# A change to a kernel

A Trainium2 kernel in raw Bass. Each change is traced through the code before it is run; then its result is given, and at the end why.

## The inputs

From the reference program:

~~~python
kernel_name = 'mk_pixart_seq_d2_seqx_r8_9e6ca7'
~~~

The reference program's inputs, by name, type and shape:

~~~text
x: float32 [4, 256, 128]
cond_1024: float32 [4, 128]
ctx_1024: float32 [4, 512, 128]
L0_xcond_ln_gamma: float32 [128]
L0_xcond_ln_beta: float32 [128]
L0_xcond_Wq: float32 [128, 128]
L0_xcond_Wk: float32 [128, 128]
L0_xcond_Wv: float32 [128, 128]
L0_xcond_router_W: float32 [384, 3]
L0_xcond_router_b: float32 [3]
L0_xcond_e_w1: float32 [3, 384, 256]
L0_xcond_e_b1: float32 [3, 256]
L0_xcond_e_w2: float32 [3, 256, 128]
L0_xcond_e_b2: float32 [3, 128]
L0_xcond_gate_w1: float32 [384, 128]
L0_xcond_gate_b1: float32 [128]
L0_xcond_gate_w2: float32 [128, 128]
L0_xcond_gate_b2: float32 [128]
L0_xcond_out_w: float32 [128, 128]
L0_xcond_out_b: float32 [128]
L1_xcond_Wq: float32 [128, 128]
L1_xcond_bq: float32 [128]
L1_xcond_Wkv: float32 [128, 256]
L1_xcond_bkv: float32 [256]
L1_xcond_Wp: float32 [128, 128]
L1_xcond_bp: float32 [128]
L1_xcond_Wss_q: float32 [128, 256]
L1_xcond_bss_q: float32 [256]
L1_xcond_Wss_kv: float32 [128, 256]
L1_xcond_bss_kv: float32 [256]
~~~

## The kernel

This version passes the check below. Parts that the changes do not touch are left out, as marked.

~~~python
from contextlib import ExitStack
import concourse.bass as bass
from concourse import mybir
F32 = mybir.dt.float32
BF16 = mybir.dt.bfloat16
ACT = mybir.ActivationFunctionType
ALU = mybir.AluOpType
AX_X = mybir.AxisListType.X
P = 128
B = 4
T, TC = 256, 2
S, SC = 512, 4
E, RC = 3, 2
NH, DH = 16, 8
GH = 4
NG = NH // GH
PV_EARLY, PV_SILU, PV_PARTS, PV_W2T, PV_ALL = 1, 3, 9, 10, 11
QT = 32
NZ = E * RC + 1
NP = 3
KR = NP * NP * DH
EPS = 1e-5
SCALE0 = float(P) ** -0.5
SCALE1 = float(DH) ** -0.5
R_B1, R_GB1, R_BQ, R_BK, R_BV, R_SSQ, R_SSK, R_COND, R_EB2, R_OB, R_GB2, R_BP = 0, 6, 7, 8, 9, 10, 12, 14, 18, 21, 22, 23
NR = 24
R_GAMMA, R_BETA = 0, 1
NBZ = NZ + 1
C_EB = B * NBZ
C_GB = C_EB + E
C_BO = C_GB + 1
NCB = C_BO + 1
NADA = 4
FRONT = ["ctxT", "nxT", "qm", "s0_0", "s0_1", "p0T_0", "p0T_1", "pc"]
BACK = ["hkvT", "lgT", "kproj", "vproj", "hid_0", "hid_1", "hid_2", "hid_3", "eo_0", "eo_1", "xqT", "qproj"]
MHALF = NG * (GH * TC + 1) // 2
NU = 2 * NH
FRONT_STAGES = ["start", "ctxT", "nxT", "qm", "s0", "p0T", "pc"]
BACK_STAGES = ["hkvT", "lgT", "kproj", "vproj", "route", "hid_0", "hid_1", "act_0", "hid_2", "act_1", "hid_3",
               "act_2", "act_3", "eo", "x1", "xqT", "qproj"]
BY_SCALARE = ["ctxT", "nxT", "p0T_0", "pc", "hkvT", "vproj"]
def maxima_of_groups(g):
    first, second = [("tile", (g, k)) for k in range(GH * TC)], [("tile", (g + 1, k)) for k in range(GH * TC)]
    return first + second[:1] + [("rows", g)] + second[1:] + [("rows", g + 1)]
MAXIMA = maxima_of_groups(0) + maxima_of_groups(2)
def merged(*lists):
    keyed = [((n + 0.5) / len(items), m, n, item) for m, items in enumerate(lists) for n, item in enumerate(items)]
    return [item for _, _, _, item in sorted(keyed, key=lambda k: k[:3])]
def schedule():
    heads = []
    for u in range(NU):
        heads.append(("this", "unit", u))
        if u % (2 * GH) == 1 and u > 1:
            heads.append(("this", "pv", u // (2 * GH) - 1))
    heads.append(("this", "pv", NG - 1))
    front = [("ahead", "stage", name) for name in FRONT_STAGES]
    back = [("next", "stage", name) for name in BACK_STAGES]
    late_maxima = [("this", *m) for m in maxima_of_groups(2)]
    early_maxima = [("next", *m) for m in maxima_of_groups(0)]
    after = [("this", "after", n) for n in range(4)]
    return ([("this", "values", 0), ("ahead", "load", 0), ("next", "load_x", 0)]
            + merged(back, heads[:CUT], late_maxima) + [("next", "k_rows", 0), ("next", "q_rows", 0)]
            + merged(front, heads[CUT:]) + merged(early_maxima, after)
            + [("next", "resid", 0), ("this", "store", 0)])
CUT = 22
ORDER = schedule()
FIRST = [("ahead", "load", 0), ("ahead", "stage", "start"), ("ahead", "stage", "ctxT"), ("ahead", "prep", 1),
         ("ahead", "stage", "nxT"), ("ahead", "prep", 2), ("ahead", "stage", "qm"), ("ahead", "stage", "s0"),
         ("ahead", "prep", 3), ("ahead", "stage", "p0T"), ("ahead", "prep", 4), ("ahead", "stage", "pc"),
         ("ahead", "prep", 5), ("ahead", "prep", 6), ("ahead", "prep", 7)]
def of(*whose):
    return [o for o in ORDER if o[0] in whose]
def walk(shares, order, this, following, ahead):
    for whose, kind, which in order:
        if kind in shares:
            shares[kind]({"this": this, "next": following, "ahead": ahead}[whose], which)
HIDDEN = [f"hid_{k}" for k in range(4)]
ACTIVATED = [f"act_{k}" for k in range(4)]
def turn_of(name):
    if name in FRONT:
        return 2, len(FRONT), FRONT.index(name)
    k = BACK.index(name)
    return k % 2, len(BACK) // 2, k // 2
CREDIT = 16
class Chain:
    def __init__(self, eng, sem, per):
        self.eng, self.sem, self.per = eng, sem, per
    def begin(self, b):
        self.base, self.n = b * self.per, 0
    def step(self, ins):
        self.n += 1
        ins.then_inc(self.sem, 1)
    def link(self, ins):
        self.step(ins)
        self.wait()
    def wait(self):
        self.eng.wait_ge(self.sem, self.base + self.n)
    def end(self):
        assert self.n == self.per, (self.n, self.per)
def build(nc, a, out):
    with ExitStack() as ctx:
        def sb(name, shape, dt=F32):
            return ctx.enter_context(nc.sbuf_tensor(name, shape, dt))
        def sem(name):
            return ctx.enter_context(nc.semaphore(name))
# ... lines 106 to 135 left out
        bias_t = sb("bias_t", [NP * NCB, P], BF16)
        bias_rows = sb("bias_rows", [NP, NCB, P], BF16)
        bias_cur = sb("bias_cur", [NP, NBZ, P], BF16)
        ident = sb("ident", [P, P])
        identb = sb("identb", [P, P], BF16)
# ... lines 141 to 179 left out
        resid = sb("resid", [P, TC, P])
# ... lines 181 to 198 left out
        mx = sb("mx", [P, TC, NH])
        mr = sb("mr", [P, 2, TC, GH])
        mparts = sb("mparts", [P, TC, NP, GH], BF16)
        mT = sb("mT", [NP * GH, 2, T], BF16)
        ps = ctx.enter_context(nc.psum_tensor("ps", [P, 8, 512], F32))
        SB, XB, OB, BB, FB = 0, 2, 4, (5, 7), 6
        q_scr = nc.dram_tensor("q_scr", (NP, DH, NH, T), BF16, kind="Internal").ap()
        k_scr = nc.dram_tensor("k_scr", (DH, NP, NH, S), BF16, kind="Internal").ap()
# ... lines 207 to 211 left out
        s_brows = sem("s_brows")
        s_gw2h = sem("s_gw2h")
        s_bcur = sem("s_bcur")
# ... lines 215 to 254 left out
        s_xf = [sem("s_xf0"), sem("s_xf1")]
        s_xd = [sem("s_xd0"), sem("s_xd1")]
        s_mp = sem("s_mp")
        s_mrow = [sem("s_mrow0"), sem("s_mrow1")]
        s_cv = sem("s_cv")
# ... lines 260 to 267 left out
        s_tick = sem("s_tick")
        free_again = [*s_done, s_o, s_od, s_pe, s_y, s_x1, s_kscr, s_qscr, *s_st, s_sc, *s_xd, *s_mrow, s_res, s_vt, s_out, s_pd]
        NWALL = 14
        ST_DMAS = 2 * NP
        def need(eng, s, value, hold=False):
            if isinstance(value, int) and value <= 0:
                return
            if s in free_again:
                value = value + CREDIT
            eng.wait_ge(s, value)
            if hold:
                eng.sem_inc(s_tick, 1)
        def full(eng, b, name, hold=False):
            q, per, k = turn_of(name)
            need(eng, s_full[q], b * per + k + 1, hold)
        def done(eng, b, name, hold=False):
            q, per, k = turn_of(name)
            need(eng, s_done[q], b * per + k + 1, hold)
        def room(eng, b, name):
            q, per, k = turn_of(name)
            need(eng, s_done[q], b * per + k)
        def bank(name):
            q, _, _ = turn_of(name)
            return ps[:, FB if q == 2 else BB[q], :]
        def filled(name, ins):
            ins.then_inc(s_full[turn_of(name)[0]], 1)
        def emptied(name, ins):
            ins.then_inc(s_done[turn_of(name)[0]], 1)
        def chunks(name):
            return bank(name).rearrange("p (c t) -> p c t", c=SC)
        def ada_col(k):
            return cur[:, k:k + 1]
        LEAVING = {
            "ctxT": (ctxT[:], bank("ctxT"), None, None),
# ... lines 302 to 306 left out
            "hkvT": (xkvT[:], bank("hkvT"), ada_col(2), ada_col(3)),
            "kproj": (kf[:], bank("kproj"), None, cols[:, R_BK:R_BK + 1]),
            "vproj": (vst[:].rearrange("p c d -> p (c d)"), bank("vproj"), None, None),
            "xqT": (xqT[:], bank("xqT")[:, 0:T], ada_col(0), ada_col(1)),
        }
        block = ctx.enter_context(nc.Block())
        @block.sync
        def _(sp):
            def v(name, r):
                return a[name].rearrange("(r d) -> r d", r=r)
            def at(t, b):
                return t[b:b + 1] if isinstance(b, int) else t[bass.ds(b, 1)]
            def waits(*pairs):
                for s, x in pairs:
                    need(sp, s, x, hold=not isinstance(x, int))
            def load(b, _):
                q, per, k = turn_of("pc")
                waits((s_done[q], (b - 1) * per + k + 1))
                sp.dma_start(x_sb[:], at(a["x"].rearrange("b (c p) d -> b p c d", p=P), b)).then_inc(s_x, 16)
                sp.dma_start(c_sb[:], at(a["ctx_1024"].rearrange("b (c p) d -> b p c d", p=P), b)).then_inc(s_c, 16)
            def load_x(b, _):
                waits((s_x1, b))
                sp.dma_start(x_again[:], at(a["x"].rearrange("b (c p) d -> b p c d", p=P), b)).then_inc(s_xa, 16)
            def k_rows(b, _):
                waits((s_kp, b + 1), (s_st[0], b * ST_DMAS * 16), (s_st[1], b * ST_DMAS * 16))
                for i in range(NP):
                    sp.dma_start(k_scr[:, i, :, :].rearrange("d h t -> h d t"), kp[:, i, :]).then_inc(s_kscr, 16)
            def q_rows(b, _):
                waits((s_qp, b + 1))
                for i in range(NP):
                    sp.dma_start(q_scr[i].rearrange("d h t -> h d t"), qp[:, i, :]).then_inc(s_qscr, 16)
                for half in range(2):
                    h0, h1 = half * NH // 2, (half + 1) * NH // 2
                    waits((s_kscr, (b + 1) * NP * 16), (s_qscr, (b + 1) * NP * 16), (s_sc, (b - 1) * NU + 2 * h1))
                    for i in range(NP):
                        r = slice(i * NP * DH, (i + 1) * NP * DH)
                        sp.dma_start(k_st[r, h0:h1, :], k_scr[:, :, h0:h1, :]).then_inc(s_st[half], 16)
                        sp.dma_start(q_st[r, h0:h1, :],
                                     q_scr[i, :, h0:h1, :].rearrange("d h t -> d (h t)").unsqueeze(1)
                                     .to_broadcast([DH, NP, NH // 2 * T])).then_inc(s_st[half], 16)
            def rows(b, g):
                m = MAXIMA.index(("rows", g))
                waits((s_xd[m % 2], b * MHALF + m // 2 + 1), (s_sc, (b - 1) * NU + 2 * GH * (g + 1)))
                sp.dma_start(q_st[KR:KR + NP, g * GH:(g + 1) * GH, :], mT[:, g % 2, :]).then_inc(s_mrow[g % 2], 16)
            def store(b, _):
                waits((s_y, b + 1))
                sp.dma_start(at(out.rearrange("b (c p) d -> b p c d", p=P), b), y_sb[:]).then_inc(s_out, 16)
            shares = dict(load=load, load_x=load_x, k_rows=k_rows, q_rows=q_rows, rows=rows, store=store)
            load(0, 0)
            for k, name in ((R_GAMMA, "L0_xcond_ln_gamma"), (R_BETA, "L0_xcond_ln_beta")):
                sp.dma_start(early_rows[k:k + 1, :], v(name, 1)).then_inc(s_early, 16)
            for i, name in enumerate(("L0_xcond_Wq", "L0_xcond_Wk", "L0_xcond_Wv")):
                sp.dma_start(w_qkv[:, i, :], a[name]).then_inc(s_early, 16)
            for k in (1, 2, 0):
                sp.dma_start(w1[:, k, :, :], a["L0_xcond_e_w1"].rearrange("e (k c) r -> k c e r", k=3)[k])\
                    .then_inc(s_wall, 16)
            sp.dma_start(gw1[:], a["L0_xcond_gate_w1"].rearrange("(k c) r -> c k r", k=3)).then_inc(s_wall, 16)
            sp.dma_start(rw[:], a["L0_xcond_router_W"].rearrange("(k c) r -> c k r", k=3)).then_inc(s_wall, 16)
            sp.dma_start(w2[:], a["L0_xcond_e_w2"].rearrange("e (k r) h -> r (e k) h", k=RC)).then_inc(s_wall, 16)
            sp.dma_start(vec_rows[R_B1:R_B1 + E * RC, :],
                         a["L0_xcond_e_b1"].rearrange("e (k r) -> (e k) r", k=RC)).then_inc(s_rows, 16)
            for r, n, name in ((R_GB1, 1, "L0_xcond_gate_b1"), (R_BQ, 1, "L1_xcond_bq"), (R_BK, 2, "L1_xcond_bkv"),
                               (R_SSQ, 2, "L1_xcond_bss_q"), (R_SSK, 2, "L1_xcond_bss_kv"),
                               (R_OB, 1, "L0_xcond_out_b"), (R_GB2, 1, "L0_xcond_gate_b2"), (R_BP, 1, "L1_xcond_bp")):
                sp.dma_start(vec_rows[r:r + n, :], v(name, n)).then_inc(s_rows, 16)
            sp.dma_start(vec_rows[R_COND:R_COND + B, :], a["cond_1024"]).then_inc(s_rows, 16)
            sp.dma_start(vec_rows[R_EB2:R_EB2 + E, :], a["L0_xcond_e_b2"]).then_inc(s_rows, 16)
            for t, name in ((ow, "L0_xcond_out_w"), (wssq, "L1_xcond_Wss_q"), (wssk, "L1_xcond_Wss_kv"),
                            (wp1, "L1_xcond_Wp"), (gw2, "L0_xcond_gate_w2"), (wq1, "L1_xcond_Wq"),
                            (wkv1, "L1_xcond_Wkv")):
                sp.dma_start(t[:], a[name]).then_inc(s_wall, 16)
            sp.dma_start(rb[:], v("L0_xcond_router_b", E)).then_inc(s_wall, 16)
            sp.wait_ge(s_const, 1)
            sp.wait_ge(s_zero, 1)
            sp.dma_start(k_st[KR:KR + NP, :, :], onesb[:]).then_inc(s_ones, 16)
            sp.wait_ge(s_pv, PV_ALL)
            sp.dma_start(bias_rows[:], bias_t[:]).then_inc(s_brows, 16)
            walk(shares, of("next", "ahead"), None, 0, 1)
            with sp.Fori(0, B - 2) as i:
                walk(shares, ORDER, i, i + 1, i + 2)
            walk(shares, of("this", "next"), B - 2, B - 1, None)
            walk(shares, of("this"), B - 1, None, None)
            need(sp, s_out, 16 * B)
        @block.gpsimd
        def _(pool):
            own = Chain(pool, s_cg, 5)
            def stage(b, name):
                if name == "start":
                    need(pool, s_var_a, b + 1)
                    nc.gpsimd.tensor_tensor(rstd[:], ve[:], mhalf[:], ALU.pow).then_inc(s_rstd_a, 1)
                elif name == "hkvT":
                    own.begin(b)
                    at_b = slice(b * NBZ, (b + 1) * NBZ) if isinstance(b, int) else bass.ds(b * NBZ, NBZ)
                    if isinstance(b, int) and b == 0:
                        pool.wait_ge(s_brows, 16)
                    nc.gpsimd.tensor_copy(bias_cur[:], bias_rows[:, at_b, :]).then_inc(s_bcur, 1)
                elif name == "kproj":
                    need(pool, s_kscr, b * NP * 16, hold=True)
                    done(pool, b, "kproj", hold=True)
                    own.link(nc.gpsimd.tensor_copy(kp[:, 0, :], kf[:]))
                    own.link(nc.gpsimd.tensor_tensor(kr[:, 0, :], kf[:], kp[:, 0, :], ALU.subtract))
                    pool.sem_inc(s_tick, 1)
                    own.link(nc.gpsimd.tensor_copy(kp[:, 1, :], kr[:, 0, :]))
                    own.link(nc.gpsimd.tensor_tensor(kr[:, 1, :], kr[:, 0, :], kp[:, 1, :], ALU.subtract))
                    pool.sem_inc(s_tick, 1)
                    nc.gpsimd.tensor_copy(kp[:, 2, :], kr[:, 1, :]).then_inc(s_kp, 1)
                elif name == "x1":
                    need(pool, s_var_b, b + 1)
                    own.step(nc.gpsimd.tensor_tensor(rstd1[:], ve1[:], mhalf[:, 0:TC], ALU.pow))
                    own.wait()
                    pool.sem_inc(s_rstd_b, 1)
            def residual(b, _):
                need(pool, s_y, b, hold=True)
                nc.gpsimd.tensor_copy(resid[:], x1[:]).then_inc(s_res, 1)
                own.end()
            def values(b, _):
                done(pool, b, "vproj", hold=True)
                need(pool, s_o, NG * b, hold=True)
                nc.gpsimd.tensor_copy(vtile[:, :, :, 0:DH], vst[:].rearrange("p c (h d) -> p c h d", h=NH))\
                    .then_inc(s_vt, 1)
            def prep(_, n):
                if n == 7:
                    pool.wait_ge(s_wall, 16 * NWALL)
                    nc.gpsimd.tensor_scalar(gw2h[:], gw2[:], 0.5, None, ALU.mult).then_inc(s_gw2h, 1)
            shares = dict(stage=stage, resid=residual, values=values, prep=prep)
            for s in free_again:
                pool.sem_inc(s, CREDIT)
            nc.gpsimd.memset(ident[:], 0.0).then_inc(s_cc, 1)
            pool.wait_ge(s_cc, 1)
            nc.gpsimd.affine_select(out=ident[:], in_=ident[:], compare_op=ALU.not_equal, fill=1.0, base=0,
                                    pattern=[[-1, P]], channel_multiplier=1).then_inc(s_ident, 1)
            nc.gpsimd.memset(biases[:], 0.0)
            nc.gpsimd.memset(onesb[:], 1.0)
            nc.gpsimd.memset(mhalf[:], -0.5)
            nc.gpsimd.memset(vtile[:], 0.0).then_inc(s_cc, 1)
            pool.wait_ge(s_cc, 2)
            pool.wait_ge(s_ident, 1)
            nc.gpsimd.tensor_copy(identb[:], ident[:])
            nc.gpsimd.memset(vtile[:, :, :, DH:DH + 1], 1.0).then_inc(s_const, 1)
            walk(shares, FIRST, None, None, 0)
            walk(shares, of("next", "ahead"), None, 0, 1)
            with pool.Fori(0, B - 2) as i:
                walk(shares, ORDER, i, i + 1, i + 2)
            walk(shares, of("this", "next"), B - 2, B - 1, None)
            walk(shares, of("this"), B - 1, None, None)
        @block.scalar
        def _(act):
            def stage(b, name):
                for leaving in ([name] if name in LEAVING else ["p0T_0", "p0T_1"] if name == "p0T" else []):
                    if leaving in BY_SCALARE:
                        to, source, scale, bias = LEAVING[leaving]
# ... lines 458 to 462 left out
                        if name == "vproj":
                            need(act, s_vt, b, hold=True)
                        if scale is None and bias is None:
                            emptied(leaving, nc.scalar.copy(to, source))
                        else:
                            emptied(leaving, nc.scalar.activation(to, source, ACT.Identity, bias=bias,
                                                                  scale=1.0 if scale is None else scale))
                if name == "s0":
                    for t in range(TC):
# ... lines 472 to 474 left out
                elif name in HIDDEN:
                    k = HIDDEN.index(name)
                    n = min(2, NZ - 2 * k)
                    full(act, b, name)
# ... lines 479 to 483 left out
                elif name == "eo":
                    for t in range(TC):
                        full(act, b, f"eo_{t}")
                        nc.scalar.activation(tg[:, t, :], bank(f"eo_{t}")[:, E * P:], ACT.Tanh, scale=0.5)\
                            .then_inc(s_tg, 1)
            def unit(b, u):
                h, half = divmod(u, 2)
                g, j = divmod(h, GH)
                if u % (2 * GH) == 0:
                    need(act, s_o, NG * b + g - 1, hold=True)
                need(act, s_sc, NU * b + u + 1)
                nc.scalar.activation(probs[:, g % 2, j, half * 2 * T:(half + 1) * 2 * T], ps[:, SB + u % 2, :],
                                     ACT.Exp).then_inc(s_pe, 1)
            shares = dict(stage=stage, unit=unit)
            def prep(_, n):
                if n == 5:
                    nc.scalar.memzero(k_st[64:P, :, :].rearrange("p h t -> p (h t)").bitcast(F32))
                    nc.scalar.memzero(q_st[64:P, :, :].rearrange("p h t -> p (h t)").bitcast(F32))\
                        .then_inc(s_zero, 1)
                elif n == 4:
                    act.wait_ge(s_pp, 4)
                    nc.scalar.copy(cols[:], ps[:, 7, 0:NR]).then_inc(s_ps, 1)
                    act.wait_ge(s_ps, 1)
                    nc.scalar.activation(silu_t[:], cols[:, R_COND:R_COND + B], ACT.Tanh, scale=0.5)\
                        .then_inc(s_ps, 1)
# ... lines 509 to 516 left out
        def _(pe):
            def mm(out, lhsT, rhs, start=True, stop=True):
                return nc.tensor.matmul(out, lhsT, rhs, start=start, stop=stop)
            def turn(out, in_, idn):
                return nc.tensor.transpose(out, in_, idn)
            def prep(_, n):
                if n == 1:
                    pe.wait_ge(s_early, 16 * 5)
# ... lines 525 to 548 left out
                elif n == 6:
                    pe.wait_ge(s_ps, 1)
                    cond = cols[:, R_COND:R_COND + B]
                    for z in range(NZ):
                        lhsT = gw1[:, 2, :] if z == NZ - 1 else w1[:, 2, z // RC, z % RC * P:(z % RC + 1) * P]
                        mm(ps[:, 7, z * B:(z + 1) * B], lhsT, cond)
                    mm(ps[0:E, 7, NZ * B:NBZ * B], rw[:, 2, :], cond)
                    mm(ps[:, 7, C_EB:C_EB + E], ow[:], cols[:, R_EB2:R_EB2 + E])
                    mm(ps[:, 7, C_BO:C_BO + 1], wp1[:], cols[:, R_BV:R_BV + 1])
                    pe.wait_ge(s_pv, PV_SILU)
                    for k, w in enumerate((wssq, wssk)):
                        for j in range(2):
                            z = 2 * k + j
# ... lines 562 to 569 left out
            def bias(out, lhsT, rhs):
                mm(out, lhsT, rhs, stop=False)
            def stage(b, stage_name):
                def begin(name):
                    room(pe, b, name)
                    return bank(name)
                if stage_name == "ctxT":
                    o = begin("ctxT")
# ... lines 578 to 587 left out
                elif stage_name == "qm":
                    o = begin("qm")
                    if isinstance(b, int) and b == 0:
                        pe.wait_ge(s_mqk, 1)
                    done(pe, b, "nxT")
# ... lines 593 to 598 left out
                elif stage_name == "hkvT":
                    o = begin("hkvT")
                    if isinstance(b, int) and b == 0:
                        pe.wait_ge(s_pv, PV_ALL)
                    need(pe, s_cn, b + 1)
# ... lines 604 to 609 left out
                    filled("kproj", mm(o, wkv1[:, 0:P], xkvT[:]))
                elif stage_name == "p0T":
                    for t in range(TC):
                        o = begin(f"p0T_{t}")
                        need(pe, s_p0, TC * b + t + 1)
                        for c in range(SC):
                            last = turn(o[:, c * P:(c + 1) * P], p0[:, t, c * P:(c + 1) * P], ident[:])
                        filled(f"p0T_{t}", last)
                elif stage_name == "vproj":
                    o = begin("vproj")
                    for c in range(SC):
                        last = mm(o[:, c * P:(c + 1) * P], xkvT[:, c * P:(c + 1) * P], wkv1[:, P:2 * P])
                    filled("vproj", last)
                elif stage_name == "pc":
                    o = begin("pc")
                    done(pe, b, "p0T_1")
                    for c in range(SC):
                        last = mm(o[:, 0:T], c_sb[:, c, :], p0T[:, c, :], start=(c == 0), stop=(c == SC - 1))
                    filled("pc", last)
                elif stage_name == "lgT":
                    o = begin("lgT")
                    need(pe, s_bcur, b + 1)
                    done(pe, b, "pc")
                    for t in range(TC):
                        ot = o[:, t * E:(t + 1) * E]
                        bias(ot, onesb[0:NP, 0:P], bias_cur[:, NZ, 0:E])
                        mm(ot, nxT[:, t * P:(t + 1) * P], rw[:, 0, :], start=False, stop=False)
                        last = mm(ot, pcT[:, t * P:(t + 1) * P], rwev[:], start=False)
                    filled("lgT", last)
                elif stage_name in HIDDEN:
                    k = HIDDEN.index(stage_name)
                    o = begin(stage_name)
                    for z in range(2 * k, min(2 * k + 2, NZ)):
                        if z < NZ - 1:
                            wa, wb = w1[:, 0, z // RC, z % RC * P:(z % RC + 1) * P], w1ev[:, z * P:(z + 1) * P]
                        else:
                            wa, wb = gw1[:, 0, :], gw1ev[:]
                        oz = o[:, (z - 2 * k) * T:(z - 2 * k + 1) * T]
                        bias(oz, bias_cur[:, z, :], onesb[0:NP, :])
                        mm(oz, wa, nxT[:], start=False, stop=False)
                        last = mm(oz, wb, pcT[:], start=False)
                    filled(stage_name, last)
                elif stage_name == "eo":
                    if isinstance(b, int) and b == 0:
                        pe.wait_ge(s_gw2h, 1)
                    for t in range(TC):
# ... lines 656 to 658 left out
                        done(pe, b, "hid_2")
                        bias(o, onesb[0:NP, 0:P], bias_rows[:, C_EB:C_EB + E + 1, :].rearrange("p c n -> p (c n)"))
                        for e in range(E):
                            for k in range(RC):
# ... lines 663 to 675 left out
            def maxima_bank(b, m):
                need(pe, s_xd[m % 2], b * MHALF + m // 2, hold=True)
                return ps[:, XB + m % 2, :]
            def tile(b, gk):
                g, k = gk
                h, t = g * GH + k // TC, k % TC
                m = MAXIMA.index(("tile", gk))
                if k == 0:
                    need(pe, s_st[g // 2], (b + 1) * ST_DMAS * 16, hold=True)
                o = maxima_bank(b, m)
                mm(o, q_st[0:KR, h, t * P:(t + 1) * P], k_st[0:KR, h, :]).then_inc(s_xf[m % 2], 1)
            def rows(b, g):
                m = MAXIMA.index(("rows", g))
                need(pe, s_mp, NG * b + g + 1, hold=True)
                o = maxima_bank(b, m)[0:NP * GH, :].bitcast(BF16)
                for t in range(TC):
                    last = turn(o[:, t * P:(t + 1) * P],
                                mparts[:, t, :, :].rearrange("p i h -> p (i h)"), identb[:])
                last.then_inc(s_xf[m % 2], 1)
            def unit(b, u):
                h, half = divmod(u, 2)
                g = h // GH
                if u == 0:
                    pe.wait_ge(s_ones, 16)
                if u % (2 * GH) == 0:
                    need(pe, s_mrow[g % 2], 16 * (2 * b + g // 2 + 1), hold=True)
                need(pe, s_pe, NU * b + u - 1)
                for j in range(2):
                    c = 2 * half + j
                    last = mm(ps[:, SB + u % 2, j * T:(j + 1) * T], k_st[:, h, c * P:(c + 1) * P], q_st[:, h, :])
                last.then_inc(s_sc, 1)
            def pv(b, g):
                if g == 0:
                    need(pe, s_vt, b + 1)
                need(pe, s_pe, NU * b + 2 * (g + 1) * GH)
                need(pe, s_od, NG * b + g)
                need(pe, s_pd, 4 * b)
                for c in range(SC):
                    for j in range(GH):
                        last = mm(ps[j * QT:(j + 1) * QT, OB, 0:T], vtile[:, c, g * GH + j, :],
                                  probs[:, g % 2, j, c * T:(c + 1) * T], start=(c == 0), stop=(c == SC - 1))
                last.then_inc(s_o, 1)
            def after(b, n):
                need(pe, s_pd, 4 * b + n)
                if n < 2:
# ... lines 721 to 741 left out
        def _(dve):
            V = nc.vector
            steps = Chain(dve, s_pv, PV_ALL)
            steps.begin(0)
            def prep(_, n):
                dve.wait_ge(s_pp, n)
                if n == 1:
# ... lines 749 to 802 left out
            top = Chain(dve, s_cx, 4)
            def stage(b, stage_name):
                if stage_name == "hkvT":
                    own.begin(b)
                    at_b = slice(b, b + 1) if isinstance(b, int) else bass.ds(b, 1)
                    dve.wait_ge(s_ada, 3)
                    V.tensor_copy(cur[:], ada[:, at_b, :].rearrange("p a v -> p (a v)")).then_inc(s_cur, 1)
                for leaving in ([stage_name] if stage_name in LEAVING else
                                ["p0T_0", "p0T_1"] if stage_name == "p0T" else []):
# ... lines 812 to 825 left out
                if stage_name == "start":
# ... lines 827 to 833 left out
                    ahead.step(last)
                    ahead.wait()
                    dve.sem_inc(s_tick, 1)
                    for t in range(TC + SC):
# ... lines 838 to 861 left out
                elif stage_name in ACTIVATED:
                    k = ACTIVATED.index(stage_name)
                    name = HIDDEN[k]
                    n = min(2, NZ - 2 * k)
# ... lines 866 to 870 left out
                elif stage_name == "lgT":
                    full(dve, b, "lgT")
                    lgT = bank("lgT")[:, 0:TC * E].rearrange("p (t e) -> p t e", e=E)
                    own.link(V.tensor_reduce(rmx[:], lgT, AX_X, ALU.max))
                    emptied("lgT", V.tensor_tensor(rd[:], lgT, rmx[:].unsqueeze(2).to_broadcast([P, TC, E]),
                                                   ALU.subtract))
                    done(dve, b, "lgT")
                    dve.sem_inc(s_rd, 1)
                elif stage_name == "route":
                    need(dve, s_re, b + 1)
                    own.link(V.tensor_reduce(rsum[:], re[:], AX_X, ALU.add))
                    own.link(V.reciprocal(rinv[:], rsum[:]))
                    own.link(V.tensor_tensor(pr[:], re[:], rinv[:].unsqueeze(2).to_broadcast([P, TC, E]), ALU.mult))
                elif stage_name == "eo":
                    for t in range(TC):
                        name = f"eo_{t}"
                        o = bank(name)
                        need(dve, s_tg, TC * b + t + 1)
                        own.link(V.tensor_scalar(yacc[:, 0, t, :], o[:, 0:P], pr[:, t, 0:1], None, ALU.mult))
                        own.link(V.scalar_tensor_tensor(yacc[:, 1, t, :], o[:, P:2 * P], pr[:, t, 1:2],
                                                        yacc[:, 0, t, :], ALU.mult, ALU.add))
                        emptied(name, V.scalar_tensor_tensor(yacc[:, 2, t, :], o[:, 2 * P:3 * P], pr[:, t, 2:3],
# ... lines 893 to 896 left out
                elif stage_name == "x1":
                    own.link(V.scalar_tensor_tensor(ug[:], tg[:], 1.0, yacc[:, E - 1, :, :], ALU.add, ALU.mult))
                    need(dve, s_res, b)
                    need(dve, s_xa, 16 * (b + 1))
                    own.step(V.scalar_tensor_tensor(x1[:], ug[:], 0.5, x_again[:], ALU.mult, ALU.add))
                    own.wait()
                    dve.sem_inc(s_x1, 1)
                    for t in range(TC):
                        last = V.bn_stats(st1[:, t, :], x1[:, t, :])
                    own.step(last)
                    own.wait()
                    dve.sem_inc(s_tick, 1)
                    for t in range(TC):
                        last = V.bn_aggr(mv1[:, t, :], st1[:, t, :])
                    own.link(last)
                    V.tensor_scalar(ve1[:], mv1[:, :, 1], EPS, None, ALU.add).then_inc(s_var_b, 1)
                    need(dve, s_rstd_b, b + 1)
                    for t in range(TC):
                        last = V.tensor_scalar(xn1[:, t, :], x1[:, t, :], mv1[:, t, 0:1], rstd1[:, t:t + 1],
                                               ALU.subtract, ALU.mult)
                    last.then_inc(s_xn1, 1)
                elif stage_name == "qproj":
                    full(dve, b, "qproj")
                    emptied("qproj", V.tensor_scalar(qf[:], bank("qproj")[:, 0:T], cols[:, R_BQ:R_BQ + 1], SCALE1,
                                                     ALU.add, ALU.mult))
                    done(dve, b, "qproj")
                    need(dve, s_qscr, b * NP * 16)
                    own.link(V.tensor_copy(qp[:, 0, :], qf[:]))
                    own.link(V.tensor_tensor(qr[:, 0, :], qf[:], qp[:, 0, :], ALU.subtract))
                    own.link(V.tensor_copy(qp[:, 1, :], qr[:, 0, :]))
                    own.link(V.tensor_tensor(qr[:, 1, :], qr[:, 0, :], qp[:, 1, :], ALU.subtract))
                    V.tensor_copy(qp[:, 2, :], qr[:, 1, :]).then_inc(s_qp, 1)
                    own.end()
            def tile(b, gk):
                g, k = gk
                h, t = g * GH + k // TC, k % TC
                m = MAXIMA.index(("tile", gk))
                need(dve, s_xf[m % 2], b * MHALF + m // 2 + 1)
                V.tensor_reduce(mx[:, t, h:h + 1], ps[:, XB + m % 2, :], AX_X, ALU.max, negate=True)\
                    .then_inc(s_xd[m % 2], 1)
                if k == GH * TC - 1:
                    top.begin(NG * b + g)
                    for turn_of in (m, m - 1):
                        need(dve, s_xd[turn_of % 2], b * MHALF + turn_of // 2 + 1)
                    mg = mx[:, :, g * GH:(g + 1) * GH]
                    top.link(V.tensor_copy(mparts[:, :, 0, :], mg))
                    top.link(V.tensor_tensor(mr[:, 0], mg, mparts[:, :, 0, :], ALU.subtract))
                    top.link(V.tensor_copy(mparts[:, :, 1, :], mr[:, 0]))
                    top.link(V.tensor_tensor(mr[:, 1], mr[:, 0], mparts[:, :, 1, :], ALU.subtract))
                    V.tensor_copy(mparts[:, :, 2, :], mr[:, 1]).then_inc(s_mp, 1)
                    top.end()
            def rows(b, g):
                m = MAXIMA.index(("rows", g))
                need(dve, s_mrow[g % 2], 16 * (2 * b + g // 2))
                need(dve, s_xf[m % 2], b * MHALF + m // 2 + 1)
                V.tensor_copy(mT[:, g % 2, :], ps[0:NP * GH, XB + m % 2, :].bitcast(BF16)[:, 0:T])\
                    .then_inc(s_xd[m % 2], 1)
            def pv(b, g):
                need(dve, s_o, NG * b + g + 1)
                V.tensor_copy(o_sb[:, g, :], ps[:, OB, 0:T]).then_inc(s_od, 1)
            def after(b, n):
                if n < 2:
                    t = n
                    if t == 0:
                        late.begin(b)
                    o = ps[:, OB, :].rearrange("p (h q) -> p h q", q=QT)
                    need(dve, s_post, 4 * b + t + 1)
                    late.link(V.reciprocal(rs1[:, t, :], o[:, :, DH]))
                    V.tensor_tensor(on[:, t, :].rearrange("p (h d) -> p h d", d=DH), o[:, :, 0:DH],
                                    rs1[:, t, :].unsqueeze(2).to_broadcast([P, NH, DH]), ALU.mult)\
                        .then_inc(s_pd, 1)
                elif n == 2:
                    need(dve, s_post, 4 * b + 3)
                    V.tensor_copy(onT[:], ps[:, OB, 0:T]).then_inc(s_pd, 1)
                else:
                    need(dve, s_post, 4 * b + 4)
                    need(dve, s_res, b + 1)
                    need(dve, s_out, 16 * b)
                    V.tensor_tensor(y_sb[:], ps[:, OB, 0:T].rearrange("p (t d) -> p t d", d=P), resid[:],
                                    ALU.add).then_inc(s_pd, 1)
                    need(dve, s_pd, 4 * b + 4)
                    dve.sem_inc(s_y, 1)
                    late.end()
            shares = dict(stage=stage, prep=prep, tile=tile, rows=rows, pv=pv, after=after)
            walk(shares, FIRST, None, None, 0)
            walk(shares, of("next", "ahead"), None, 0, 1)
            with dve.Fori(0, B - 2) as i:
                walk(shares, ORDER, i, i + 1, i + 2)
            walk(shares, of("this", "next"), B - 2, B - 1, None)
            walk(shares, of("this"), B - 1, None, None)
_INS = [
    "x", "cond_1024", "ctx_1024", "L0_xcond_ln_gamma", "L0_xcond_ln_beta", "L0_xcond_Wq", "L0_xcond_Wk",
    "L0_xcond_Wv", "L0_xcond_router_W", "L0_xcond_router_b", "L0_xcond_e_w1", "L0_xcond_e_b1", "L0_xcond_e_w2",
    "L0_xcond_e_b2", "L0_xcond_gate_w1", "L0_xcond_gate_b1", "L0_xcond_gate_w2", "L0_xcond_gate_b2",
    "L0_xcond_out_w", "L0_xcond_out_b", "L1_xcond_Wq", "L1_xcond_bq", "L1_xcond_Wkv", "L1_xcond_bkv",
    "L1_xcond_Wp", "L1_xcond_bp", "L1_xcond_Wss_q", "L1_xcond_bss_q", "L1_xcond_Wss_kv", "L1_xcond_bss_kv",
]
def kernel(**inputs):
    import numpy as _np
    import concourse.bacc as _bacc
    from concourse import mybir as _mybir
    from concourse.bass_utils import run_bass_kernel_spmd as _run
    nc = _bacc.Bacc("TRN2", target_bir_lowering=False, num_devices=1)
    arrays, aps = {}, {}
    for name in _INS:
        array = _np.ascontiguousarray(inputs[name])
        arrays[f"in_{name}"] = array
        aps[name] = nc.dram_tensor(f"in_{name}", array.shape, _mybir.dt.from_np(array.dtype),
                                   kind="ExternalInput").ap()
    out = nc.dram_tensor("out_0", (B, T, P), _mybir.dt.float32, kind="ExternalOutput").ap()
    build(nc, aps, out)
    r = _run(nc, [arrays], core_ids=[0])
    return r.results[0]["out_0"]
~~~

## The check

Each version is built for the chip and then run in the instruction-level simulator with its race detector on. The run must end, and the outputs must be finite and agree with the reference within bounds. A version can fail by a data race, a semaphore race, a deadlock, NaN or inf, wrong values, a read of memory that it has not written, or a refusal by the build. The simulator fills memory that was never written with NaN and refuses most reads of bytes that still belong to an earlier tile.

## Change 1, to the kernel above

~~~diff
--- before.py
+++ after.py
@@ -62,7 +62,7 @@
             + merged(back, heads[:CUT], late_maxima) + [("next", "k_rows", 0), ("next", "q_rows", 0)]
             + merged(front, heads[CUT:]) + merged(early_maxima, after)
             + [("next", "resid", 0), ("this", "store", 0)])
-CUT = 22
+CUT = 30
 ORDER = schedule()
 FIRST = [("ahead", "load", 0), ("ahead", "stage", "start"), ("ahead", "stage", "ctxT"), ("ahead", "prep", 1),
          ("ahead", "stage", "nxT"), ("ahead", "prep", 2), ("ahead", "stage", "qm"), ("ahead", "stage", "s0"),
~~~

### Trace

1. The diff has one hunk. `CUT = 22` becomes `CUT = 30`. It alters `heads[:CUT]` and `heads[CUT:]` in `schedule()`, so the shared `ORDER` changes. The order of `unit` and `pv` items moves against `back`, `late_maxima` and `front`. Banks `SB`, `XB`, `OB`, and semaphores `s_mrow`, `s_xf`, `s_xd`, `s_sc`, `s_pe`, `s_o` are concerned. No buffer, shape or operand changes.

2. The contents of `heads`. Units 0 to 9 take indices 0 to 9. `pv` 0 follows unit 9 at index 10. Unit 16 is index 17, unit 17 is 18, `pv` 1 is 19, unit 19 is 21. Unit 24 is index 26, unit 25 is 27, `pv` 2 is 28, unit 26 is 29. Unit 31 is 34 and `pv` 3 is 35, 36 items in all. With `CUT` 22 the first merge held units 0 to 19; with 30 it holds units 0 to 26. Units 20 to 26 and `pv` 2 move into the merge with `back` and `late_maxima`.

3. The late maxima. `maxima_of_groups(2)` gives tiles (2,0) to (2,7) at n = 0 to 7, tile (3,0) at 8, `rows` 2 at 9, tiles (3,1) to (3,7) at 10 to 16, `rows` 3 at 17: 18 items. `merged` sorts by `(n + 0.5) / len(items)`. So `rows` 2 has key 9.5/18 = 0.528, tile (3,7) has 16.5/18 = 0.917, `rows` 3 has 17.5/18 = 0.972.

4. Does group 2 still get its rows before unit 16? Unit 16 waits on `s_mrow[0]` through `if u % (2 * GH) == 0`. Its key was 17.5/22 = 0.795 and is now 17.5/30 = 0.583. That is after 0.528, so the transposes of `rows` 2 are still issued first in the PE stream. The margin shrinks but the order holds. Units 0 and 8 use rows 0 and 1, from `early_maxima` of the preceding pass, so they are unaffected.

5. Does group 3 get its rows before unit 24? Before the change unit 24 lay in `heads[22:]`, merged with `front` after the whole first merge. Now its key is 26.5/30 = 0.883, which is before tile (3,7) at 0.917 and before `rows` 3 at 0.972. The PE stream thus issues unit 24 first.

6. The wait there, with b = 0 in the first loop trip: `need(pe, s_mrow[g % 2], 16 * (2 * b + g // 2 + 1), hold=True)` with g = 3 asks `s_mrow[1]` for 16 * 2 = 32. `s_mrow` is in `free_again`, so `CREDIT` makes it 48. Supply: 16 from the pool's `pool.sem_inc(s, CREDIT)`, 16 from the DMA of `rows` 1 in the prologue, giving 32. The missing 16 must come from the DMA of `rows(0, 3)`.

7. Can that DMA be issued? For `rows` 3, m = 35. The sync engine waits for `s_xd[1]` at b * 18 + 17 + 1 = 18, plus the credit. The 18th increment is the DVE's copy in `rows`, which waits for `s_xf[1]` at 18. Odd m values before unit 24 on the PE are 1 to 33, which is 17 increments. The 18th is `last.then_inc(s_xf[m % 2], 1)` in the PE's `rows(0, 3)`, behind unit 24. In addition `s_mp` for group 3 needs the DVE to have reduced tile (3,7), whose matmul is also behind unit 24.

8. Could the PE pass by the wait? `need` emits `eng.wait_ge` in the PE's own stream, ahead of the later instructions. The Trainium skill's TensorE page allows only LDWEIGHTS to be pulled ahead, with MATMULs staying in program order; nothing there lets the matmul of tile (3,7) precede unit 24. No other code increments `s_mrow[1]`. The cycle PE → sync → DVE → PE is closed.

9. Other moved items up to that point. Units 0 to 23, `pv` 0 and `pv` 1 come earlier against the stages. Probability buffers are guarded by `need(act, s_o, NG * b + g - 1, hold=True)`, the score banks by `need(pe, s_pe, NU * b + u - 1)`, bank 4 by the `s_od` and `s_pd` waits. These count units, `pv` groups and `after` steps, not places of the order, and those items keep their order among themselves, so they hold. Parts of `stage`, `after` and `prep` are left out and cannot be checked, but nothing printed points to a race in front of the stall.

10. Weighing: the group 3 cycle is met in the first loop trip on every schedule, because it rests on PE program order and exact counts. No earlier fault appears in the printed lines. The forecast is a deadlock with the PE held at unit 24.

Verdict before the run: it deadlocks (chance of passing: 2 in 100).

### Result

The version deadlocked.

~~~text
DeadlockException: Deadlock detected!
simulate(): machine quiescent with 8 timeline(s) still parked — deadlock:
  Core 0: SP waits for DVE, DVE waits for PE, PE waits for SP.
  The program has branches, so an instruction said to be still to come may never run.
  Core 0: SP is stuck at I-173 (EventSemaphore, just before kernel.py:350): s_xd1 (Sem156) is 33 and must be >= 34. DVE I-2801 (TensorReduce, kernel.py:935) adds 1 on each pass of its loop, and DVE is stuck in that loop at I-3005; 44 more instructions would add to it.
  Core 0: DVE is stuck at I-3005 (TensorScalarPtr, kernel.py:820): s_full0 (Sem122) is 11 and must be >= 12. PE I-1240 (Matmult, kernel.py:521) adds 1 on each pass of its loop, and PE is stuck in that loop at I-1556; 11 more instructions would add to it.
  Core 0: PE is stuck at I-1556 (EventSemaphore, just before kernel.py:519): s_mrow1 (Sem159) is 32 and must be >= 48. SP I-178 (DMACopy, kernel.py:350) would add 16, but comes 3 instructions after I-173, where SP is stuck; 4 more instructions would add to it.
  Core 0: ACT is stuck at I-709 (Activation, kernel.py:495): s_sc (Sem145) is 40 and must be >= 41. PE I-1213 (Matmult, kernel.py:519) adds 1 on each pass of its loop, and PE is stuck in that loop at I-1556; 95 more instructions would add to it.
  Core 0: PL is stuck at I-452 (TensorTensor, kernel.py:396): s_var_a (Sem116) is 2 and must be >= 3. DVE I-3100 (TensorScalarPtr, kernel.py:840) would add 1, but comes 46 in
~~~

## Trying a fix

Steps 5 to 7 found it: PE parks at unit 24 with s_mrow1 at 32 of 48, SP's rows 3 holds s_xd1 at 33 of 34, and DVE waits on s_full0, 11 of 12, for PE. `CUT = 30` exposed the missing order; rows 3 must precede unit 24.

~~~diff
--- before.py
+++ after.py
@@ -59,6 +59,8 @@
     early_maxima = [("next", *m) for m in maxima_of_groups(0)]
     after = [("this", "after", n) for n in range(4)]
+    gated = min(CUT, heads.index(("this", "unit", 3 * 2 * GH)))
+    first = merged(heads[:gated], late_maxima) + heads[gated:CUT]
     return ([("this", "values", 0), ("ahead", "load", 0), ("next", "load_x", 0)]
-            + merged(back, heads[:CUT], late_maxima) + [("next", "k_rows", 0), ("next", "q_rows", 0)]
+            + merged(back, first) + [("next", "k_rows", 0), ("next", "q_rows", 0)]
             + merged(front, heads[CUT:]) + merged(early_maxima, after)
             + [("next", "resid", 0), ("this", "store", 0)])
~~~

The inner merge ends before unit 24, so all 18 late maxima precede it, and the outer merge keeps that order. Unit 16, at 17.5/26 = 0.673, still follows rows 2 at 0.528. Units 24 to 26 and pv 2 remain in the first part. The waits count units and maxima, so they should hold. The remaining risk is a dependency of a stage in the left-out lines on the changed interleaving. Chance of passing: 88 in 100.

The patched version passed the check.

The run confirms that no wait stalls and that values and races are clean in the simulator; it was not run on a chip. The patch cures the fault: `rows` 3 now precedes unit 24, and `CUT = 30` stays. Given up is the pacing of the late maxima over all of `heads[:CUT]`; they are packed beside its first 26 items. Setting `CUT` to 26 would also put unit 24 after them, but shorten the first part; that was not run.

## Why change 1 failed

The rule is in the code: `need` puts a wait in the engine's own stream, so nothing that leads to the awaited increment may lie behind that wait in the same stream. `CUT = 22` kept this without stating it: unit 24 lay in `heads[CUT:]`, and that part is emitted after the whole merge that holds `late_maxima`.

A chip would hang too (not run): the counts cannot be met, and the Trainium skill's page on debugging hangs lists unsatisfiable semaphore waits as a cause.

The trace in hindsight. The forecast was right, and by the real cause. Step 5 decided it with the sort keys, and steps 6 and 7 gave the counts that the message prints. Step 7 follows the ring through DVE's `rows` copy; the message shows DVE parked sooner, at `xqT` of b = 1 (key 15.5/17 = 0.912), whose matmul also lies behind unit 24 on PE. Step 9 left parts of `stage`, `after` and `prep` unseen. The failing run could not clear those lines for a schedule that gets further; the patched version ran through them to the end and passed.

To carry over. When a split point or merge fraction reorders a shared schedule, compute the sort key of each consumer and of the last item that feeds its semaphore, for every group, and check that no engine meets the wait before its own share of the producer chain.
